# A change to a kernel

A Trainium2 kernel in raw Bass for eight cores. Each change is traced through the code before it is run; then its result is given, and at the end why.

## The inputs

From the reference program:

~~~python
kernel_name = 'mk_xattn_ffn_d4_seqx_r8_1b7636'
~~~

The reference program's inputs, by name, type and shape, before any split over the cores:

~~~text
x: float32 [8, 128, 128]
ctx_1024: float32 [8, 128, 128]
L0_xattn_in_proj_w: float32 [384, 128]
L0_xattn_in_proj_b: float32 [384]
L0_xattn_out_w: float32 [128, 128]
L0_xattn_out_b: float32 [128]
L0_ffn_ln_gamma: float32 [128]
L0_ffn_ln_beta: float32 [128]
L0_ffn_abel_w: float32 [128, 128]
L0_ffn_abel_b: float32 [128]
L0_ffn_moe_gate_w: float32 [128, 8]
L0_ffn_moe_gate_b: float32 [8]
L0_ffn_ew1: float32 [8, 128, 256]
L0_ffn_eb1: float32 [8, 256]
L0_ffn_ew2: float32 [8, 256, 128]
L0_ffn_eb2: float32 [8, 128]
L0_ffn_gens: float32 [3, 128, 128]
L0_ffn_gc_w: float32 [256, 1]
L0_ffn_gc_b: float32 [1]
L1_xattn_Wq: float32 [128, 128]
L1_xattn_bq: float32 [128]
L1_xattn_Wk: float32 [128, 128]
L1_xattn_bk: float32 [128]
L1_xattn_Wv: float32 [128, 128]
L1_xattn_bv: float32 [128]
L1_xattn_Wo: float32 [128, 128]
L1_xattn_bo: float32 [128]
L1_xattn_w1: float32 [64, 3]
L1_xattn_b1: float32 [64]
L1_xattn_w2: float32 [64, 64]
L1_xattn_b2: float32 [64]
L1_xattn_w3: float32 [1, 64]
L1_xattn_b3: float32 [1]
L1_ffn_w1: float32 [8, 512, 128]
L1_ffn_w2: float32 [8, 128, 256]
L1_ffn_router_w: float32 [8, 128]
L2_xattn_Wq: float32 [128, 128]
L2_xattn_Wk: float32 [128, 128]
L2_xattn_Wv: float32 [128, 128]
L2_xattn_Wo: float32 [128, 128]
L2_ffn_w_gate: float32 [512, 128]
L2_ffn_w_up: float32 [512, 128]
L2_ffn_w_down: float32 [128, 512]
L3_xattn_Wq: float32 [128, 512]
L3_xattn_Wkv: float32 [128, 1024]
L3_xattn_null_kv: float32 [2, 64]
L3_xattn_ln_q_g: float32 [512]
L3_xattn_ln_q_b: float32 [512]
L3_xattn_ln_out_g: float32 [512]
L3_xattn_ln_out_b: float32 [512]
L3_xattn_Wout: float32 [512, 128]
L3_ffn_gate_w: float32 [128, 8]
L3_ffn_gate_b: float32 [8]
L3_ffn_w1: float32 [8, 128, 512]
L3_ffn_b1: float32 [8, 512]
L3_ffn_w2: float32 [8, 512, 128]
L3_ffn_b2: float32 [8, 128]
~~~

## The kernel

This version passes the check below. Parts that the changes do not touch are left out, as marked.

~~~python
import concourse.bass as bass
from concourse import mybir
from contextlib import ExitStack
CORES = 8
T, D = 128, 128
NH, HD = 16, 8
GR, HG = 4, 4
E = 8
EPS = 1e-5
NEG = -1.0e30
LOG_T_MIN, LOG_T_MAX = -2.302585092994046, 2.302585092994046
LN2 = 0.6931471805599453
LOG_SCALE = -1.5 * LN2
MAGIC = 1.5 * 2.0 ** 23
LH, LD = 8, 64
INNER = LH * LD
BLOCKS = INNER // 128
# ... lines 18 to 33 left out
LOADS = [("l0_wq", "l0_bk"), ("l0_bv", "gc_b"), ("l1_wq", "l1_gate"), ("l2_wq", "null_v"), ("l2_wg", "l2_wd"),
# ... lines 35 to 48 left out
def build(nc, x_in, ctx_in, gens_in, consts_in, params_in, rows_in, moe0_in, moe1_in, moe2_in, out):
# ... lines 50 to 52 left out
    HG_SCALE = HD ** -0.5
    ctx = ExitStack()
    with ctx:
        def sb(name, shape, dt=fp32):
            return ctx.enter_context(nc.sbuf_tensor(name, shape, dt))
        def sem(name):
            return ctx.enter_context(nc.semaphore(name))
# ... lines 60 to 78 left out
        def const(name):
            at, n = CONST_AT[name]
            return consts[:, at:at + n]
# ... lines 82 to 87 left out
        ident = sb("ident", [128, 128])[:]
        mask4 = sb("mask4", [128, HG])
        identb = sb("identb", [128, 128], bf16)
# ... lines 91 to 102 left out
        xnT = sb("xnT", [D, 8, T])
# ... lines 104 to 107 left out
        Kmr = sb("Kmr", [D, HG * T], f32r)
        qTr = sb("qTr", [D, T], f32r)
        rstd_row = sb("rstd_row", [D, T])
        qscaled = sb("qscaled", [D, T])
        TILE = 32
        Vz = sb("Vz", [T, GR * (HG * TILE + HD)])
# ... lines 114 to 120 stand in the diff
        F = sb("F", [128, 3, NH])
        qsum = sb("qsum", [D, 1])
        ksum = sb("ksum", [D, 1])
# ... lines 124 to 131 stand in the diff
        lg = sb("lg", [T, 3, E])
        pr = sb("pr", [T, E])
        mx = sb("mx", [T, 3, 8])
        ix = sb("ix", [T, 3, 8], u32)
        ixf = sb("ixf", [T, 3, 2])
        eq = sb("eq", [T, 2, E])
# ... lines 138 to 142 left out
        Ein = hs[:].rearrange("p k n -> p (k n)")
# ... lines 144 to 168 left out
        km = sb("km", [128, 5, BLOCKS])
        blocks = lambda a: a.rearrange("p (j n) -> p j n", j=BLOCKS)
        qe, o3, qs, qeT, EkT, Ek, Bd = [late[:, INNER * k:INNER * (k + 1)] for k in range(3, 10)]
        weights_scaled = [qs, qe, o3]
        qeT, EkT, Bd = blocks(qeT), blocks(EkT), blocks(Bd)
        nullpart = blocks(late[:, 10 * INNER:10 * INNER + BLOCKS * LD])
        qg = late[:, 0:2 * INNER].rearrange("p (k n) -> p k n", k=2)
        gwo, V3 = blocks(wr[:, 0]), wr[:, 1]
        Bs = gjunk[:].rearrange("p k (s n) -> p (k s) n", n=LD)
# ... lines 178 to 185 left out
        bank = [ctx.enter_context(nc.psum_tensor(f"bank{i}", [128, 512], fp32)) for i in range(8)]
        xnT_at, q_at, oT_at, lg_at = slice(0, 128), slice(128, 256), slice(256, 384), slice(384, 384 + E)
        x_loaded, ctx_loaded, consts_loaded, masks_loaded, gens_loaded, rows_loaded, stored = [sem(n) for n in (
            "x_loaded", "ctx_loaded", "consts_loaded", "masks_loaded", "gens_loaded", "rows_loaded", "stored")]
        params_loaded = [sem(f"params_loaded{i}") for i in range(len(LOADS))]
        moe_loaded = [[sem(f"moe{m}_loaded{i}") for i in range(E // EXPERTS_PER_LOAD)] for m in range(3)]
        ones_made, vz_made, caus_made, bd_made, ident_made, gamma_made, gwo_made = [sem(n) for n in (
            "ones_made", "vz_made", "caus_made", "bd_made", "ident_made", "gamma_made", "gwo_made")]
        dchain, pchain = sem("dchain"), sem("pchain")
        x_ready, mv_ready, xn_ready, xnT_ps, xnT_ready = [sem(n) for n in (
            "x_ready", "mv_ready", "xn_ready", "xnT_ps", "xnT_ready")]
        kv_ps, k_ready, km_ready, v_ready = [sem(n) for n in ("kv_ps", "k_ready", "km_ready", "v_ready")]
        q_ps, q_ready, s_ps, max_ready, st_ps, exp_ready, av_done, oT_ready, out_ps = [
            sem(n) for n in ("q_ps", "q_ready", "s_ps", "max_ready", "st_ps", "exp_ready", "av_done",
# ... lines 200 to 207 stand in the diff
        high_summed, low_summed = sem("high_summed"), sem("low_summed")
        head_exp_ready, rstd_ps, rstd_row_ready, q_scaled = [sem(n) for n in (
            "head_exp_ready", "rstd_ps", "rstd_row_ready", "q_scaled")]
        centred_ready, late_ready = sem("centred_ready"), sem("late_ready")
        wgt_ready, wT_ps, wT_ready, bias_ps = [sem(n) for n in ("wgt_ready", "wT_ps", "wT_ready", "bias_ps")]
        acc_done = [sem(f"acc_done{m}") for m in range(3)]
        veps_ready, rstd_ready, ve3_ready, rs3_ready, neghalf_made = [sem(n) for n in (
            "veps_ready", "rstd_ready", "ve3_ready", "rs3_ready", "neghalf_made")]
        lg_ps, gap_ready, gap_done = sem("lg_ps"), sem("gap_ready"), sem("gap_done")
        up_ps, h_ready, down_ps = [sem(n) for n in ("up_ps", "h_ready", "down_ps")]
        abel_ps, abel_ready, xres_ready, y_ready, yT_ps, yT_ready, r_ps, gz_ready, tanh_ready = [sem(n) for n in (
            "abel_ps", "abel_ready", "xres_ready", "y_ready", "yT_ps", "yT_ready", "r_ps", "gz_ready",
            "tanh_ready")]
        wabs_ready, wtot_ps, wsc_ready, wscaled, wq_ready = [sem(n) for n in (
            "wabs_ready", "wtot_ps", "wsc_ready", "wscaled", "wq_ready")]
        xq_ready, xqT_ps, xqT_ready, asc_ready, gu_ps, gate_ready, scale_ready, hr_ready, hr_other, hq_ready, hqT_ps, hqT_ready, dn_ps = [sem(n) for n in (
            "xq_ready", "xqT_ps", "xqT_ready", "asc_ready", "gu_ps", "gate_ready", "scale_ready", "hr_ready", "hr_other", "hq_ready", "hqT_ps", "hqT_ready", "dn_ps")]
        kT3_ps, kmax_ready, ekT_ready, ek_ps, ek_ready, v3_ps, v3_ready, ctx_ps, ctx_copied, bd_ready, null_ready, null_made = [
            sem(n) for n in ("kT3_ps", "kmax_ready", "ekT_ready", "ek_ps", "ek_ready", "v3_ps", "v3_ready", "ctx_ps", "ctx_copied",
                             "bd_ready", "null_ready", "null_made")]
        lno_ps, lno_ready, q3_ps, qs_ready, qe_ready, qeT_ps, qeT_ready, o3_ps, o3_ready, o3T_ps, o3T_ready, y3_ps = [sem(n) for n in (
            "lno_ps", "lno_ready", "q3_ps", "qs_ready", "qe_ready", "qeT_ps", "qeT_ready", "o3_ps", "o3_ready", "o3T_ps", "o3T_ready", "y3_ps")]
        block = ctx.enter_context(nc.Block())
        HALVES = [slice(0, INNER // 2), slice(INNER // 2, INNER)]
        HEAD_HALVES = [slice(0, LH // 2), slice(LH // 2, LH)]
# ... lines 233 to 238 left out
        TURN = {0: 1, 1: 2, 2: 3, 3: 4, 4: 5, 6: 6, 7: 7}
        CHUNKS = [w2 // 128 for _, w2, _ in MOE_W]
        S_BANKS = [[0, 1, 2, 5], [0, 1, 2, 3], [0, 1, 2, 3]]
        UP_RING = [[0, 1], [0, 1, 5, 3], [0, 1, 2, 3]]
        DOWN_BANKS = [[2, 3, 2, 3, 2, 3, 2, 7], [6, 7, 2], [6, 7]]
        up_at = lambda m, e: bank[UP_RING[m][e % len(UP_RING[m])]]
# ... lines 245 to 253 stand in the diff
        LATE = 6
        WARM, EARLY_FILL, LATER_FILL = 9, 3, 2
        @block.sync
        def _(sp):
            def load_params(n):
                first, last = LOADS[n]
                lo, hi = PARAM_AT[first][0], sum(PARAM_AT[last])
                sp.dma_start(params[:, lo:hi], params_in[:, lo:hi]).then_inc(params_loaded[n], 16)
            def load_output_weights(K):
                lo = PARAM_AT[f"l{K}_wo"][0]
                by_tile = params_in[:, lo:lo + D].rearrange("(r s d) n -> s r d n", r=GR, s=HG)
                for s in range(HG):
                    sp.dma_start(wo_by_tile[TILE * s:TILE * (s + 1), K], by_tile[s]).then_inc(wo_loaded[K], 16)
            def load_experts(m):
                for i in range(E // EXPERTS_PER_LOAD):
                    e = slice(EXPERTS_PER_LOAD * i, EXPERTS_PER_LOAD * (i + 1))
                    place, to = experts_of([moe0, moe1, moe2][m], m), e
                    if m == 2 and i >= E // EXPERTS_PER_LOAD // 2:
                        sp.wait_ge(down_ps, E)
                        place, to = experts_of(moe0, 2), slice(e.start - E // 2, e.stop - E // 2)
# ... lines 274 to 298 left out
        def _(pool):
            steps = [0]
            def link(ins):
                steps[0] += 1
                ins.then_inc(pchain, 1)
                pool.wait_ge(pchain, steps[0])
# ... lines 305 to 317 left out
            nc.gpsimd.memset(Oz[:], 0.0).then_inc(vz_made, 1)
# ... lines 319 to 321 left out
            def value_columns(K):
# ... lines 323 to 325 left out
                nc.gpsimd.tensor_copy(head_columns[:, :, :, 0:HD], V[:, K].rearrange("p (r s d) -> p r s d", r=GR, s=HG)).then_inc(vz_ready, 1)
            def head_keys(K):
                pool.wait_ge(k_ready, K)
                pool.wait_ge(ident_made, 3)
                pool.wait_ge(st_ps, GR * K)
# ... lines 331 to 337 left out
            def linear_context():
                pool.wait_ge(ctx_copied, 2)
# ... lines 340 to 342 left out
                for s in range(2):
                    rr = slice(64 * s, 64 * s + 64)
# ... lines 345 to 369 left out
            link(nc.gpsimd.tensor_scalar(xres[:, 0], x[:], mv[:, 1, 0:1], rstd[:, 8:9], ALU.subtract, ALU.mult))
# ... lines 371 to 377 left out
            nc.gpsimd.tensor_copy(causq[:], const("causal_q"))
            nc.gpsimd.tensor_copy(causk[:], const("causal_k")).then_inc(caus_made, 1)
            head_keys(1)
            pool.wait_ge(params_loaded[2], 16)
            for a, gain in enumerate((1.0 / (T * T), -1.0 / T, 1.0 / ((T - 1) * T))):
                nc.gpsimd.tensor_scalar(w1f[:, a], par("t_w1", 64 * a, 64), gain, None, ALU.mult).then_inc(w1_made, 1)
            nc.gpsimd.tensor_scalar(bqs[:], par("l1_bq"), HG_SCALE, None, ALU.mult).then_inc(w1_made, 1)
# ... lines 385 to 390 stand in the diff
            deviation(3)
            value_columns(2)
            head_keys(2)
            linear_context()
            deviation(4)
            pool.wait_ge(params_loaded[5], 16)
            nc.gpsimd.tensor_tensor(gwo, par("l3_wo").rearrange("p (j d) -> p j d", j=BLOCKS),
                                    par("lno_g").unsqueeze(2).broadcast_to([128, BLOCKS, D]), ALU.mult).then_inc(gwo_made, 1)
# ... lines 399 to 403 left out
        def _(act):
            copy = lambda dst, src: nc.scalar.activation(dst, src, ACT.Copy)
            def norm_turned(n):
                act.wait_ge(xnT_ps, TURN[n])
                src = bank[4][:, xnT_at]
                if n in (3, 7):
                    copy(rstd_row[:], src).then_inc(centred_ready, 1)
                else:
                    copy(xnT[:, n], src).then_inc(xnT_ready, 1)
            def keys_values(K, ps):
# ... lines 414 to 416 left out
                if K == 2:
                    copy(kT[:, K], bank[ps][:, 0:128]).then_inc(k_ready, 1)
                else:
                    nc.scalar.activation(kT[:, K], bank[ps][:, 0:128], ACT.Identity, bias=par(f"l{K}_bk"),
                                         accum_out=ksum[:]).then_inc(k_ready, 1)
                values_copied(K, ps)
# ... lines 423 to 430 stand in the diff
                    copy(rstd_row[:], bank[RSTD_BANKS[2 * K]][:, 0:T]).then_inc(rstd_row_ready, 1)
                else:
                    act.wait_ge(q_ps, 1)
                if K == 1:
                    keys_values(2, 3)
                    act.wait_ge(q_scaled, 1)
                    act.wait_ge(w1_made, 4)
                    nc.scalar.activation(qT[:, 0], qscaled[:], ACT.Identity, bias=bqs[:],
# ... lines 439 to 453 stand in the diff
                        nc.scalar.activation(tmlp[:, k, :], bank[2][0:64, NH * k:NH * (k + 1)], ACT.Gelu,
                                             bias=par(f"t_b{k + 1}")[0:64]).then_inc(mlp_ready, 1)
                    act.preload_act_table(ACT.Exp)
                    act.wait_ge(logt_ready, 1)
                    act.wait_ge(ones_made, 2)
                    act.wait_ge(st_ps, 2 * GR)
                    nc.scalar.activation(tinv[:], logt[:], ACT.Exp, scale=-1.0, bias=log_gain[:]).then_inc(tinv_ready, 1)
                    act.wait_ge(tinv_ready, 1)
                    for h in range(HG):
                        nc.scalar.activation(Ex[:, T * h:T * (h + 1)], bank[ST_BANKS[1][0]][:, T * h:T * (h + 1)], ACT.Exp,
                                             scale=tinv[:, h:h + 1]).then_inc(head_exp_ready, 1)
                    for r in range(1, GR):
                        cols = slice(HG * T * r, HG * T * (r + 1))
                        act.wait_ge(ein_ready, r)
                        last = nc.scalar.activation(Ex[:, cols], Ein[:, cols], ACT.Exp)
                        last.then_inc(exp_ready, 2 if r == 1 else 1)
# ... lines 470 to 476 stand in the diff
                        nc.scalar.activation(qTr[:], src, ACT.Identity, bias=par("l0_bq")).then_inc(q_ready, 1)
                        nc.scalar.activation(qT[:, 0], src, ACT.Identity, bias=par("l0_bq")).then_inc(q_ready, 1)
                        act.wait_ge(kv_ps, 2)
                        copy(V[:, 0], bank[6][:, 0:128]).then_inc(v_ready, 1)
                        for a in range(2):
                            act.wait_ge(gen_ps, a + 1)
                            copy(gen2[:, a], bank[6 + a][:, 0:384].rearrange("p (g n) -> p g n", g=3)).then_inc(gen2_ready, 1)
                    for r in range(GR):
                        act.wait_ge(st_ps, GR * K + r + 1)
                        if K and r == 0:
                            act.wait_ge(av_done, K)
                        nc.scalar.activation(Ex[:, HG * T * r:HG * T * (r + 1)], bank[ST_BANKS[K][r]][:], ACT.Exp,
                                             scale=HG_SCALE).then_inc(exp_ready, 1)
                    if K == 0:
                        act.preload_act_table(ACT.Gelu)
            def squared_half(k, a):
                act.wait_ge(sq_ps, 2 * k + a + 1)
                return copy(pws[(k + 1) % 2][:, a], bank[6 + a][:, 0:384].rearrange("p (g n) -> p g n", g=3))
            def linear_keys():
                act.wait_ge(kmax_ready, 3)
                for j in range(BLOCKS):
                    nc.scalar.activation(EkT[:, j], bank[6][:, T * j:T * (j + 1)], ACT.Exp, bias=km[:, 1, j:j + 1],
                                         accum_out=km[:, 2, j:j + 1])
                nc.scalar.activation(km[:, 3], km[:, 0], ACT.Exp).then_inc(ekT_ready, 1)
            def experts(m):
                if m:
                    norm_turned([1, 3, 7][m])
                def router():
                    act.wait_ge(gap_ready, m + 1)
                    if m == 1:
                        nc.scalar.activation(pr[:], lg[:, 1], ACT.Exp, bias=sm[:, 1, 0:1],
                                             accum_out=sm[:, 1, 1:2]).then_inc(gap_done, 1)
                    else:
                        nc.scalar.activation(sm[:, m, 1:2], sm[:, m, 0:1], ACT.Tanh, scale=0.5).then_inc(gap_done, 1)
                if m == 0:
                    router()
                for e in range(E):
                    if m != 1 and e == 3:
# ... lines 515 to 517 left out
                        copy(wT[:], bank[4][0:E, oT_at]).then_inc(wT_ready, 1)
# ... lines 519 to 522 left out
                    if m == 1:
                        nc.scalar.activation(hg[:, e % RING], src[:, 0:256], ACT.Tanh, scale=0.5).then_inc(tanh_gate, 1)
# ... lines 525 to 541 left out
                    if m == 1 and 2 <= e < 5:
                        act.wait_ge(params_loaded[4], 16)
                        nc.scalar.activation(weights_scaled[e - 2], par(("l2_wg", "l2_wu", "l2_wd")[e - 2]), ACT.Abs,
                                             accum_out=wabs[:, e - 2:e - 1]).then_inc(wabs_ready, 1)
                if m == 1:
                    act.wait_ge(wsc_ready, 1)
                    act.wait_ge(ones_made, 3)
                    for k in range(3):
                        nc.scalar.activation(weights_scaled[k], par(("l2_wg", "l2_wu", "l2_wd")[k]), ACT.Identity, bias=magic[:],
                                             scale=wsc[:, 1, k:k + 1]).then_inc(wscaled, 1)
# ... lines 552 to 557 left out
            def bit_ffn():
# ... lines 559 to 565 left out
                nc.scalar.activation(hr[:, HALVES[1]], hh[:, HALVES[1]], ACT.Identity, bias=magic[:],
                                     scale=hsc[:, 2:3]).then_inc(hr_other, 1)
# ... lines 568 to 596 left out
        def _(dve):
            steps = [0]
            def link(ins):
                steps[0] += 1
                ins.then_inc(dchain, 1)
                dve.wait_ge(dchain, steps[0])
            def signal(ins):
                steps[0] += 1
                ins.then_inc(dchain, 1)
                return steps[0]
            mask = mask4[:].unsqueeze(2).broadcast_to([128, HG, T])
            def layer_norm(n):
# ... lines 609 to 611 left out
                if n == 6:
                    nc.vector.tensor_scalar(xn[:, n], x[:], mv[:, n, 0:1], None, ALU.subtract).then_inc(xn_ready, 1)
                    link(nc.vector.tensor_scalar(ve3[:, 2:3], mv[:, n, 1:2], EPS, EPS, ALU.add, ALU.mult))
                    return
                if n == 5:
                    nc.vector.tensor_scalar(xn[:, n], src, mv[:, n, 0:1], None, ALU.subtract).then_inc(xn_ready, 1)
                    nc.vector.tensor_scalar(veps[:, n:n + 1], mv[:, n, 1:2], EPS, None, ALU.add).then_inc(veps_ready, 1)
                    return
                shift = EPS ** 2 / (1.0 + EPS) if n == 1 else EPS
                nc.vector.tensor_scalar(veps[:, n:n + 1], mv[:, n, 1:2], shift, None, ALU.add).then_inc(veps_ready, 1)
# ... lines 622 to 625 left out
                if n in (2, 3, 4, 7):
                    nc.vector.tensor_scalar(xn[:, n], src, mv[:, n, 0:1], None, ALU.subtract).then_inc(xn_ready, 1)
                    if n == 3:
                        residual(1)
                    if n in (3, 7):
                        dve.wait_ge(rstd_ps, RSTD_ROWS[n])
                        dve.wait_ge(centred_ready, 1 if n == 3 else 2)
                        nc.vector.tensor_tensor(xnT[:, n], rstd_row[:], bank[RSTD_BANKS[n]][:, 0:T],
                                                ALU.mult).then_inc(xnT_ready, 1)
# ... lines 635 to 668 left out
            def rotation_step(k):
                dve.wait_ge(sq_ps, 2 * SQUARINGS + k)
                nc.vector.tensor_copy([rot23, rot][k][:, 0:D], bank[6][:, 0:128]).then_inc(sq_ready, 1)
                if k == 1:
                    dve.wait_ge(sq_ready, SQUARINGS + 2)
                    nc.vector.scalar_tensor_tensor(gjunk[:, 1], rot[:, 0:D], 1.0, par("gc_m"), ALU.mult, ALU.mult,
                                                   accum_out=rot[:, D:D + 1]).then_inc(sq_ready, 1)
            def attention(K):
                layer_norm(2 * K)
                if K == 0:
                    nc.vector.tensor_copy(identb[:], ident).then_inc(ident_made, 1)
                    dve.wait_ge(ident_made, 3)
# ... lines 681 to 689 stand in the diff
                        nc.vector.scalar_tensor_tensor(qscaled[:], bank[4][:, q_at], HG_SCALE, rstd_row[:], ALU.mult,
                                                       ALU.mult).then_inc(q_scaled, 1)
                    else:
# ... lines 693 to 704 stand in the diff
                    series_fourth()
                if K == 2:
                    weight_quant(0, 1, 2)
                dve.wait_ge(av_done, K + 1)
                link(nc.vector.reciprocal(rinv[:], sums_at(K)))
                nc.vector.tensor_tensor(oT[:, K], values_at(K), rinv[:], ALU.mult).then_inc(oT_ready, 1)
# ... lines 711 to 720 left out
            sums = [0]
            def masked_keys():
                dve.wait_ge(params_loaded[0], 16)
                dve.wait_ge(kv_ps, 1)
                for masked in (Kmr, Km):
                    nc.vector.scalar_tensor_tensor(masked[:].rearrange("p (s t) -> p s t", s=HG),
# ... lines 727 to 739 stand in the diff
                def maxima(r):
# ... lines 741 to 764 stand in the diff
                dve.wait_ge(tinv_ready, 1)
                for r in range(1, GR):
                    dve.wait_ge(st_ps, GR + r + 1)
                    nc.vector.tensor_tensor(Ein[:, HG * T * r:HG * T * (r + 1)].rearrange("p (s t) -> p s t", s=HG),
                                            bank[ST_BANKS[1][r]][:].rearrange("p (s t) -> p s t", s=HG),
                                            tinv[:, HG * r:HG * (r + 1)].unsqueeze(2).broadcast_to([128, HG, T]),
                                            ALU.mult).then_inc(ein_ready, 1)
            def linear_key_maxima():
                dve.wait_ge(kT3_ps, 1)
                dve.wait_ge(params_loaded[3], 16)
                nc.vector.tensor_reduce(km[:, 0], bank[6][:].rearrange("p (j t) -> p j t", j=BLOCKS), AX.X,
                                        ALU.max).then_inc(kmax_ready, 1)
            def linear_key_shift():
                dve.wait_ge(kmax_ready, 1)
                link(nc.vector.tensor_tensor(km[:, 0], km[:, 0], par("null_k"), ALU.max))
                nc.vector.tensor_scalar(km[:, 1], km[:, 0], -1.0, None, ALU.mult).then_inc(kmax_ready, 1)
                dve.wait_ge(kmax_ready, 2)
                nc.vector.tensor_tensor(km[:, 0], par("null_k"), km[:, 1], ALU.add).then_inc(kmax_ready, 1)
            def linear_sums():
                dve.wait_ge(ekT_ready, 1)
                link(nc.vector.tensor_tensor(km[:, 2], km[:, 2], km[:, 3], ALU.add))
                link(nc.vector.reciprocal(km[:, 4], km[:, 2]))
                nc.vector.tensor_scalar(km[:, 4], km[:, 4], 8.0, None, ALU.mult).then_inc(null_ready, 1)
            def experts(m):
                layer_norm([1, 3, 7][m])
                if m == 0:
                    dve.wait_ge(xnT_ps, TURN[1])
                    dve.wait_ge(gamma_made, 1)
                    nc.vector.tensor_scalar(xnT[:, 1], bank[4][:, xnT_at], gammac[:], par("ln_beta"), ALU.mult,
                                            ALU.add).then_inc(xnT_ready, 1)
# ... lines 795 to 804 left out
                if m == 0:
                    dve.wait_ge(abel_ready, 1)
                    link(nc.vector.scalar_tensor_tensor(gjunk[:, 0], abel[:, 0], 1.0, par("gc_a"), ALU.mult, ALU.mult,
                                                        accum_out=gz[:, 0:1]))
# ... lines 809 to 882 left out
            def top_softmax(m, first, second):
                weights, inverse, total = lg[:, m], sm[:, m, 2:3], sm[:, m, 1:2]
# ... lines 885 to 929 left out
            def quant_scales(sc, guard, ready=None):
                link(nc.vector.tensor_scalar(sc[:, 1:2], sc[:, 0:1], guard, 1.0 / 127.0, ALU.max, ALU.mult))
                inverse = nc.vector.reciprocal(sc[:, 2:3], sc[:, 1:2])
# ... lines 933 to 937 left out
            def bit_ffn():
# ... lines 939 to 954 left out
                for i, c in enumerate(HALVES):
                    dve.wait_ge(gate_ready, i + 1)
                    last = nc.vector.scalar_tensor_tensor(hh[:, c], bank[1][:, c], asc[:, 5:6], hgate[:, c], ALU.mult, ALU.mult)
# ... lines 958 to 972 left out
            def linear_attention():
                layer_norm(6)
                dve.wait_ge(params_loaded[5], 16)
                heads = lambda a: a.rearrange("p (h d) -> p h d", h=LH)
# ... lines 977 to 982 left out
                for i, c in enumerate(HALVES):
                    last = nc.vector.scalar_tensor_tensor(qg[:, 0, c], bank[i][:, c], mv3[:, 0, 0:1], par("lnq_g")[:, c],
# ... lines 985 to 1001 left out
                for i, h in enumerate(HEAD_HALVES):
                    dve.wait_ge(o3_ps, i + 1)
                    nc.vector.tensor_tensor(heads(o3)[:, h], heads(bank[O3_BANKS[i]][:])[:, h],
                                            qh[:, 2, h].unsqueeze(2).broadcast_to([T, LH // 2, LD]), ALU.mult).then_inc(o3_ready, 1)
# ... lines 1006 to 1030 left out
        def _(pe):
# ... lines 1032 to 1036 left out
            def turn_norm(n):
                pe.wait_ge(xn_ready, n + 1)
                nc.tensor.transpose(bank[4][:, xnT_at], xn[:, n], ident).then_inc(xnT_ps, 1)
# ... lines 1040 to 1043 left out
            def attention(K):
                g = GR * K
                turn_norm(2 * K)
                if K == 0:
                    keep_clock(EARLY_FILL)
# ... lines 1049 to 1051 left out
                else:
                    keep_clock(1, 5)
                    scale_row(2 * K)
                pe.wait_ge(xnT_ready, TURN[2 * K])
                mm(bank[4][:, q_at], par(f"l{K}_wq"), xnT[:, 2 * K], start=True, stop=True).then_inc(q_ps, 1)
                if K == 1:
                    keep_clock(4, 5)
                if K == 0:
                    pe.wait_ge(params_loaded[FIRST_VALUES], 16)
                    mm(bank[6][:, 0:128], ctxT[:], par("l0_wv"), start=True, stop=True).then_inc(kv_ps, 1)
                    keep_clock(LATER_FILL)
# ... lines 1063 to 1065 left out
                def scores(r):
                    rr = slice(32 * r, 32 * r + 32)
                    dst = bank[S_BANKS[K][r]]
                    left, right = (qT[:, 0], Km) if K == 1 else (qTr, Kmr)
                    mm(dst[:], left[rr], right[rr], start=K < 2, stop=True).then_inc(s_ps, 1)
                def scores_turned(*groups):
                    for s in range(HG):
                        cols = slice(T * s, T * (s + 1))
                        for r in groups:
                            rr = slice(32 * r, 32 * r + 32)
# ... lines 1076 to 1092 stand in the diff
                    if K != 1 or r:
                        pe.wait_ge(exp_ready, g + r + 1)
                    def onto(dst, s, left, first):
                        tile, h = slice(TILE * s, TILE * (s + 1)), HG * r + s
                        return mm(dst[tile], left, Ex[:, T * h:T * (h + 1)], start=first, stop=True, skip_group_check=True)
                    for s in range(HG):
                        if K == 1 and r == 0:
                            pe.wait_ge(head_exp_ready, s + 1)
                        onto(values_at(K), s, Vz[:, TILE * (HG * r + s):TILE * (HG * r + s + 1)], r == 0)
                    for s in range(HG):
                        last = onto(sums_at(K), s, Oz[:, TILE * r:TILE * (r + 1)], False)
                    if r == GR - 1:
                        last.then_inc(av_done, 1)
                if K < 2:
                    pe.wait_ge(q_ready, 2 * K + 1)
                    pe.wait_ge(km_ready, 2 * K + 1)
# ... lines 1109 to 1126 stand in the diff
                        mm(hidden, w1f[0:1, 2], neghalf[0:1].broadcast_to([1, NH]), start=k == 0, stop=False)
                    pe.wait_ge(feat_ready, 1)
                    mm(hidden, w1f[:, 0], F[:, 0], start=False, stop=False)
                    mm(hidden, w1f[:, 1], negF[:], start=False, stop=False)
                    pe.wait_ge(feat_ready, 2)
                    mm(hidden, w1f[:, 2], F[:, 2], start=False, stop=True).then_inc(mlp_ps, 1)
                    pe.wait_ge(mlp_ready, 1)
                    mm(bank[2][0:64, NH:2 * NH], par("t_w2")[0:64], tmlp[:, 0], start=True, stop=True).then_inc(mlp_ps, 1)
                    mm(bank[3][:, 0:NH], ones[0:1], par("t_b3")[0:1].broadcast_to([1, NH]), start=True, stop=False)
                    pe.wait_ge(mlp_ready, 2)
                    mm(bank[3][:, 0:NH], par("t_w3")[0:64], tmlp[:, 1], start=False, stop=True).then_inc(mlp_ps, 1)
                    pe.wait_ge(ek_ready, 1)
# ... lines 1139 to 1145 stand in the diff
                elif K == 0:
                    for r in range(GR):
                        scores(r)
                    pe.wait_ge(gens_loaded, 16)
                    pe.wait_ge(v_ready, 1)
                    product_half(gen, gen, 6, 0).then_inc(gen_ps, 1)
                    pe.wait_ge(q_ready, 2)
                    pe.wait_ge(km_ready, 2)
                    scores_turned(0, 1)
                    pe.wait_ge(gen2_ready, 1)
                    for k in range(3):
                        last = nc.tensor.transpose(bank[7][:, 128 * k:128 * (k + 1)], gen2[:, 0, k, :], ident)
                    last.then_inc(gen_ps, 1)
                    less_maxima(0)
                    less_maxima(1)
                    scores_turned(2, 3)
                    less_maxima(2)
                    less_maxima(3)
                    for r in range(GR):
# ... lines 1165 to 1167 left out
                else:
                    pe.wait_ge(q_ready, 4)
                    pe.wait_ge(km_ready, 5)
                    for r in range(GR):
# ... lines 1172 to 1174 left out
                    scores_turned(*range(GR))
# ... lines 1176 to 1192 left out
                mm(out_of(K), oT[:, K], wo_by_tile[:, K], start=False, stop=True).then_inc(out_ps, 1)
# ... lines 1194 to 1200 left out
            def keep_clock(n, ps=7):
                for _ in range(n):
                    mm(bank[ps][:, 0:128], ones[:], ones[:], start=True, stop=True)
# ... lines 1204 to 1242 left out
            def experts(m):
# ... lines 1244 to 1265 left out
                def up(e):
# ... lines 1267 to 1271 left out
                    for c in range(w1 // 128):
                        cols = slice(128 * c, 128 * (c + 1))
# ... lines 1274 to 1352 left out
            def linear_attention():
# ... lines 1354 to 1367 left out
                for j in range(BLOCKS):
                    cols = slice(128 * j, 128 * (j + 1))
# ... lines 1370 to 1381 left out
                for j in range(BLOCKS):
                    cols = slice(128 * j, 128 * (j + 1))
# ... lines 1384 to 1420 left out
def kernel(**inputs):
# ... lines 1422 to 1474 left out
    def first(w1):
# ... lines 1476 to 1497 left out
~~~

## The check

Each version is built for the chip and then run in the instruction-level simulator with its race detector on. The run must end, and the outputs must be finite and agree with the reference within bounds. A version can fail by a data race, a semaphore race, a deadlock, NaN or inf, wrong values, a read of memory that it has not written, or a refusal by the build. The simulator fills memory that was never written with NaN and refuses most reads of bytes that still belong to an earlier tile.

## Change 1, to the kernel above

~~~diff
--- before.py
+++ after.py
@@ -114,7 +114,8 @@
         Oz = sb("Oz", [T, GR * (TILE + HD)])
         head_columns = Vz[:].rearrange("p (r n) -> p r n", r=GR)[:, :, 0:HG * TILE].rearrange("p r (s n) -> p r s n", s=HG)
         one_columns = Oz[:].rearrange("p (r n) -> p r n", r=GR)[:, :, 0:HD]
-        negmb = sb("negmb", [T, 2, NH], bf16)
+        negmb = sb("negmb", [T, 3, NH], bf16)
+        neg_rest = sb("neg_rest", [T, NH], bf16)
         Ex = sb("Ex", [T, NH * T])
         rinv = sb("rinv", [D, T])
         oT = sb("oT", [D, 3, T])
@@ -124,8 +125,7 @@
         negF = sb("negF", [T, NH])
         w1f = sb("w1f", [128, 3, 64])
         bqs = sb("bqs", [D, 1])
-        zsum = sb("zsum", [T, 2, NH])
-        zrec = sb("zrec", [T, 3, NH])
+        weight_squares = sb("weight_squares", [128, 1])
         tmlp = sb("tmlp", [64, 2, NH])
         logt = sb("logt", [128, NH])
         tinv = sb("tinv", [128, NH])
@@ -200,8 +200,8 @@
                              "oT_ready", "out_ps")]
         vz_ready, tanh_gate = sem("vz_ready"), sem("tanh_gate")
         wo_loaded = [sem(f"wo_loaded{K}") for K in range(3)]
-        negF_ready, w1_made, stat_ready, stat_half, feat_ready, mlp_ps, mlp_ready, logt_ready, tinv_ready, ein_ready = [sem(n) for n in (
-            "negF_ready", "w1_made", "stat_ready", "stat_half", "feat_ready", "mlp_ps", "mlp_ready", "logt_ready", "tinv_ready", "ein_ready")]
+        negF_ready, w1_made, stat_ready, square_ready, stat_ps, feat_ready, mlp_ps, mlp_ready, logt_ready, tinv_ready, ein_ready = [sem(n) for n in (
+            "negF_ready", "w1_made", "stat_ready", "square_ready", "stat_ps", "feat_ready", "mlp_ps", "mlp_ready", "logt_ready", "tinv_ready", "ein_ready")]
         gen_ps, gen2_ready, lift_ready, mid_ready, pw_summed, pw_turned, pw_ready, sq_ps, sq_ready = [sem(n) for n in (
             "gen_ps", "gen2_ready", "lift_ready", "mid_ready", "pw_summed", "pw_turned", "pw_ready", "sq_ps", "sq_ready")]
         turn_ready = sem("turn_ready")
@@ -245,9 +245,11 @@
         down_at = lambda m, e: bank[DOWN_BANKS[m][e % len(DOWN_BANKS[m])]][:, 0:D]
         AV_BANKS = [2, 2, 1]
         values_at, sums_at = [lambda K, i=i: bank[AV_BANKS[K]][:, T * i:T * (i + 1)] for i in range(2)]
+        stat_at = [bank[1][:, 0:T], bank[3][:, 0:T]]
+        LINEAR_CTX = 0
         OUT_BANKS = [3, 5, 5]
         out_of = lambda K: bank[OUT_BANKS[K]][:, 0:D]
-        ST_BANKS = [[3, 4, 0, 1], [7, 5, 4, 0], [6, 7, 5, 4]]
+        ST_BANKS = [[3, 4, 0, 1], [7, 5, 4, 6], [6, 7, 5, 4]]
         RSTD_BANKS = {2: 0, 3: 6, 4: 5, 7: 6}
         RSTD_ROWS = {2: 1, 3: 2, 4: 3, 7: 4}
         LAG = [2, 3, 2]
@@ -385,6 +387,11 @@
             deviation(2)
             pool.wait_ge(sq_ready, SQUARINGS + 2)
             nc.gpsimd.memset(Bd, 0.0).then_inc(bd_made, 1)
+            for r in range(GR):
+                heads = slice(HG * r, HG * (r + 1))
+                pool.wait_ge(negF_ready, r + 1)
+                link(nc.gpsimd.tensor_copy(negmb[:, 1, heads], negF[:, heads]))
+                nc.gpsimd.tensor_tensor(neg_rest[:, heads], negF[:, heads], negmb[:, 1, heads], ALU.subtract).then_inc(max_ready, 1)
             pool.wait_ge(null_ready, 1)
             nc.gpsimd.tensor_tensor(nullpart, km[:, 3].unsqueeze(2).broadcast_to([128, BLOCKS, LD]),
                                     par("null_v").unsqueeze(1).broadcast_to([128, BLOCKS, LD]), ALU.mult).then_inc(null_made, 1)
@@ -423,8 +430,7 @@
             def values_copied(K, ps):
                 copy(V[:, K], bank[ps][:, 128:256]).then_inc(v_ready, 1)
             def attention(K):
-                if K != 1:
-                    norm_turned(2 * K)
+                norm_turned(2 * K)
                 src = bank[4][:, q_at]
                 if K:
                     act.wait_ge(rstd_ps, RSTD_ROWS[2 * K])
@@ -439,15 +445,10 @@
                                          accum_out=qsum[:]).then_inc(q_ready, 1)
                     linear_keys()
                     for r in range(GR):
-                        act.wait_ge(negF_ready, r + 1)
-                        for h in range(HG * r, HG * (r + 1)):
-                            if h == NH - 2:
-                                last.then_inc(stat_half, 1)
-                            last = nc.scalar.activation(Ein[:, T * h:T * (h + 1)],
-                                                        bank[S_BANKS[1][r]][:, T * (h % HG):T * (h % HG + 1)],
-                                                        ACT.Exp, bias=negF[:, h:h + 1],
-                                                        accum_out=zsum[:, 0, h:h + 1])
-                        last.then_inc(stat_ready, 1)
+                        act.wait_ge(st_ps, GR + r + 1)
+                        nc.scalar.activation(Ex[:, HG * T * r:HG * T * (r + 1)], bank[ST_BANKS[1][r]][:], ACT.Exp).then_inc(stat_ready, 1)
+                    nc.scalar.activation(Ein[:, HG * T * (GR - 1):], bank[ST_BANKS[1][GR - 1]][:], ACT.Exp,
+                                         scale=2.0).then_inc(stat_ready, 1)
                     act.preload_act_table(ACT.Gelu)
                     for k in range(2):
                         act.wait_ge(mlp_ps, k + 1)
@@ -470,7 +471,7 @@
                     act.wait_ge(ctx_ps, 1)
                     for s in range(2):
                         rr = slice(64 * s, 64 * s + 64)
-                        copy(Bs[rr], bank[6][rr].rearrange("p (j e) -> p j e", j=BLOCKS)[:, :, rr]).then_inc(ctx_copied, 1)
+                        copy(Bs[rr], bank[LINEAR_CTX][rr].rearrange("p (j e) -> p j e", j=BLOCKS)[:, :, rr]).then_inc(ctx_copied, 1)
                 else:
                     if K == 0:
                         act.wait_ge(params_loaded[0], 16)
@@ -681,9 +682,8 @@
                     masked_keys()
                 if K:
                     if K == 1:
-                        dve.wait_ge(xnT_ps, TURN[2])
-                        nc.vector.tensor_copy(xnT[:, 2], bank[4][:, xnT_at]).then_inc(xnT_ready, 1)
                         linear_key_maxima()
+                        linear_key_shift()
                     dve.wait_ge(rstd_row_ready, K)
                     dve.wait_ge(q_ps, K + 1)
                     if K == 1:
@@ -693,12 +693,11 @@
                         nc.vector.tensor_tensor(qTr[:], bank[4][:, q_at], rstd_row[:], ALU.mult).then_inc(q_ready, 1)
                         nc.vector.tensor_tensor(qT[:, 1], bank[4][:, q_at], rstd_row[:], ALU.mult).then_inc(q_ready, 1)
                 if K == 1:
-                    linear_key_shift()
                     statistics()
                 else:
                     for r in range(GR):
                         dve.wait_ge(s_ps, GR * K + r + 1)
-                        nc.vector.tensor_reduce(negmb[:, K // 2, HG * r:HG * (r + 1)],
+                        nc.vector.tensor_reduce(negmb[:, K, HG * r:HG * (r + 1)],
                                                 bank[S_BANKS[K][r]][:].rearrange("p (s t) -> p s t", s=HG), AX.X, ALU.max,
                                                 negate=True).then_inc(max_ready, 1)
                 if K == 0:
@@ -727,13 +726,6 @@
                                                    bank[3][:, 0:128].unsqueeze(1).broadcast_to([D, HG, T]), par("l0_bk"), mask,
                                                    ALU.add, ALU.mult).then_inc(km_ready, 1)
             def statistics():
-                def squares(first, end):
-                    dve.wait_ge(stat_half, 1) if end == NH - 2 else dve.wait_ge(stat_ready, (end - 1) // HG + 1)
-                    for h in range(first, end):
-                        e = Ein[:, T * h:T * (h + 1)]
-                        last = nc.vector.scalar_tensor_tensor(Ex[:, T * h:T * (h + 1)], e, 1.0, e, ALU.mult, ALU.mult,
-                                                              accum_out=zsum[:, 1, h:h + 1])
-                    return last
                 dve.wait_ge(q_ready, 3)
                 dve.wait_ge(k_ready, 1)
                 nc.vector.tensor_scalar(F[:, 0], const("ind16"), qsum[:], ksum[:], ALU.mult, ALU.mult).then_inc(feat_ready, 1)
@@ -741,24 +733,24 @@
                     dve.wait_ge(s_ps, GR + r + 1)
                     nc.vector.tensor_reduce(negF[:, HG * r:HG * (r + 1)], bank[S_BANKS[1][r]][:].rearrange("p (s t) -> p s t", t=T),
                                             AX.X, ALU.max, negate=True).then_inc(negF_ready, 1)
-                maxima(0)
-                maxima(1)
-                maxima(2)
-                squares(0, HG)
-                maxima(3)
-                squares(HG, 2 * HG)
-                squares(2 * HG, 3 * HG)
-                squares(NH - HG, NH - 2)
-                dve.wait_ge(stat_ready, GR)
-                inverse = signal(nc.vector.reciprocal(zrec[:, 0], zsum[:, 0]))
-                squares(NH - 2, NH - 1)
-                dve.wait_ge(dchain, inverse)
-                signal(nc.vector.tensor_tensor(zrec[:, 1], zrec[:, 0], zrec[:, 0], ALU.mult))
-                link(squares(NH - 1, NH))
-                nc.vector.tensor_tensor(F[:, 2], zsum[:, 1], zrec[:, 1], ALU.mult).then_inc(feat_ready, 1)
+                for r in range(GR):
+                    maxima(r)
+                for r in range(GR - 1):
+                    cols = slice(HG * T * r, HG * T * (r + 1))
+                    dve.wait_ge(stat_ready, r + 1)
+                    nc.vector.tensor_tensor(Ein[:, cols], Ex[:, cols], Ex[:, cols], ALU.mult).then_inc(square_ready, 1)
+                dve.wait_ge(stat_ps, 1)
+                link(nc.vector.reciprocal(rinv[:], stat_at[0]))
+                dve.wait_ge(stat_ps, 2)
+                link(nc.vector.tensor_tensor(oT[:, 1], stat_at[1], rinv[:], ALU.mult))
+                link(nc.vector.scalar_tensor_tensor(oT[:, 1], oT[:, 1], 1.0, rinv[:], ALU.mult, ALU.mult,
+                                                    accum_out=weight_squares[:]))
+                nc.vector.tensor_scalar(F[:, 2].rearrange("p (r s) -> p r s", r=GR),
+                                        const("ind16").rearrange("p (s r) -> p r s", r=GR), weight_squares[:], 1.0 / HD,
+                                        ALU.mult, ALU.mult).then_inc(feat_ready, 1)
                 linear_sums()
                 dve.wait_ge(ek_ps, 1)
-                nc.vector.tensor_copy(Ek, bank[6][:]).then_inc(ek_ready, 1)
+                nc.vector.tensor_copy(Ek, bank[LINEAR_CTX][:]).then_inc(ek_ready, 1)
                 dve.wait_ge(mlp_ps, 3)
                 nc.vector.tensor_scalar(logt[:], bank[3][:, 0:NH], LOG_T_MIN, LOG_T_MAX, ALU.max,
                                         ALU.min).then_inc(logt_ready, 1)
@@ -1076,17 +1068,20 @@
                             mm(bank[ST_BANKS[K][r]][:, cols], Km[rr, cols], qT[rr, K // 2], start=K < 2 and s == 0,
                                stop=True, skip_group_check=True)
                 def less_maxima(r):
-                    if K == 1:
-                        pe.wait_ge(negF_ready, r + 1)
-                    else:
-                        pe.wait_ge(max_ready, GR * (K // 2) + r + 1)
+                    pe.wait_ge(max_ready, GR * K + r + 1)
                     dst = bank[ST_BANKS[K][r]]
                     for s in range(HG):
                         h = HG * r + s
-                        shift, unit = (negF[:, h:h + 1], ident) if K == 1 else (negmb[:, K // 2, h:h + 1], identb[:])
-                        last = mm(dst[:, T * s:T * (s + 1)], shift.broadcast_to([T, T]), unit,
-                                  start=False, stop=True, skip_group_check=True)
+                        for shift in [negmb[:, K]] + [neg_rest[:]] * (K == 1):
+                            last = mm(dst[:, T * s:T * (s + 1)], shift[:, h:h + 1].broadcast_to([T, T]), identb[:],
+                                      start=False, stop=True, skip_group_check=True)
                     last.then_inc(st_ps, 1)
+                def head_sums(r, i, of):
+                    for s in range(HG):
+                        tile, h = slice(TILE * s, TILE * (s + 1)), HG * r + s
+                        last = mm(stat_at[i][tile], Oz[:, TILE * r:TILE * (r + 1)], of[:, T * h:T * (h + 1)], start=r == 0,
+                                  stop=True, skip_group_check=True)
+                    return last
                 def values(r):
                     if r == 0:
                         pe.wait_ge(vz_ready, K + 1)
@@ -1109,18 +1104,25 @@
                 if K == 1:
                     for r in range(GR):
                         scores(r)
-                    scores_turned(0, 1, 2)
                     pe.wait_ge(ekT_ready, 1)
+                    scores_turned(*range(GR))
+                    for r in range(GR):
+                        less_maxima(r)
+                        if r == 2:
+                            pe.wait_ge(stat_ready, 1)
+                            head_sums(0, 0, Ex)
                     for j in range(BLOCKS):
-                        last = nc.tensor.transpose(bank[6][:, 128 * j:128 * (j + 1)], EkT[:, j], ident)
+                        last = nc.tensor.transpose(bank[LINEAR_CTX][:, 128 * j:128 * (j + 1)], EkT[:, j], ident)
                     last.then_inc(ek_ps, 1)
-                    less_maxima(0)
-                    pe.wait_ge(stat_ready, 1)
-                    scores_turned(3)
                     for r in range(1, GR):
-                        less_maxima(r)
-                    pe.wait_ge(stat_ready, 3)
-                    keep_clock(1, 1)
+                        pe.wait_ge(stat_ready, r + 1)
+                        last = head_sums(r, 0, Ex)
+                        if r == GR - 1:
+                            last.then_inc(stat_ps, 1)
+                        pe.wait_ge(square_ready, r)
+                        head_sums(r - 1, 1, Ein)
+                    pe.wait_ge(stat_ready, GR + 1)
+                    head_sums(GR - 1, 1, Ein).then_inc(stat_ps, 1)
                     pe.wait_ge(w1_made, 3)
                     hidden = bank[2][0:64, 0:NH]
                     for k in range(2):
@@ -1139,7 +1141,7 @@
                     pe.wait_ge(v3_ready, 1)
                     for j in range(BLOCKS):
                         cols = slice(128 * j, 128 * (j + 1))
-                        last = mm(bank[6][:, cols], Ek[:, cols], V3[:, cols], start=True, stop=True)
+                        last = mm(bank[LINEAR_CTX][:, cols], Ek[:, cols], V3[:, cols], start=True, stop=True)
                     last.then_inc(ctx_ps, 1)
                     for r in range(GR):
                         values(r)
~~~

### Trace

1. Hunks in order.
 - `negmb` grows from 2 to 3 rows; `neg_rest` [T,16] bf16 is new. `zsum` and `zrec` go; `weight_squares` [128,1] comes.
 - Semaphores: `stat_half` goes; `square_ready` and `stat_ps` come.
 - Banks: `stat_at` is bank 1 and bank 3, columns 0:128. `LINEAR_CTX` is bank 0. `ST_BANKS[1]` becomes [7,5,4,6].
 - Pool: a loop splits `negF` into `negmb[:,1]` plus `neg_rest` and increments `max_ready`.
 - ACT: `norm_turned(2)` now runs here; the statistics exps read the turned banks into `Ex`, and a fifth writes the last quarter of `Ein`; `Bs` is copied from bank 0.
 - DVE: the xnT copy goes, `linear_key_shift` moves up, `negmb` is indexed by K, and `statistics` is rewritten.
 - PE: `less_maxima` waits `GR*K+r+1` and uses bf16 shifts; `head_sums` is new; the K=1 sequence is reordered.

2. Space and semaphores. Per partition, `negmb` adds 32 bytes, `neg_rest` 32 and `weight_squares` 4, against 128+192 removed, so SBUF shrinks. One more semaphore is used; the total cannot be formed from the printed lines.

3. `xnT_ready`. `TURN[2]` is 3. The increments are 1 (ACT), 2 (DVE, n=1), and now 3 (ACT, `copy(xnT[:, n], src)`). ACT waits `xnT_ps` 3 first. PE waits `xnT_ready` 3 before the query matmul writes bank 4. Does ACT need DVE for it? Only for the `layer_norm(2)` behind `xnT_ps` 3: the copy precedes every `rstd_ps`, `q_scaled` and `kmax_ready` wait. The removed DVE wait served only the removed copy.

4. `linear_key_shift` moved before `rstd_row_ready`. It needs only `kmax_ready` 1 from its own engine and `null_k`, under the `params_loaded[3]` wait. The counts still run 1, 2, 3, and ACT's `linear_keys` waits 3. No cycle results.

5. `max_ready`. K=0: DVE increments to 4, and PE waits 1..4. K=1: Pool increments to 8, and PE waits 5..8. K=2: DVE increments to 12, and PE waits 9..12. Can Pool's fifth land while PE still waits for 4? Pool waits `negF_ready` 1, DVE made that after `s_ps` 5, and PE issued s_ps 5 after its K=0 waits. Can DVE's ninth meet PE's wait for 8? It follows `s_ps` 9, from PE after K=1. Both are ordered.

6. Pool placement. The loop stands behind `pool.wait_ge(sq_ready, SQUARINGS + 2)`. Previously Pool was not needed to finish `statistics`, so a late `sq_ready` would now close a cycle. The callers of `rotation_step` are left out; `series_fourth()` is in DVE attention and nothing printed puts the rotation after `statistics`. No printed line makes the cycle. Within the loop, `link` makes `tensor_copy` complete before the subtraction reads `negmb[:,1,heads]`, which covers the Trainium skill's GPSIMD warning that consecutive Pool instructions are no barrier. Both operands are SBUF, legal for Pool.

7. K=1 deadlock trace. PE: scores 0..3 give `s_ps` 5..8, then `ekT_ready` (ACT after kmax 3), then all turned scores. `less_maxima(0)` waits max_ready 5: Pool, from DVE `maxima(0)`. It gives `st_ps` 5, ACT gives `stat_ready` 1. After `less_maxima(2)`, PE waits stat_ready 1, already reachable. `less_maxima(3)` gives st_ps 8. Loop r=1: stat_ready 2, then square_ready 1. r=2: 3 and 2. r=3: 4, `stat_ps` 1, then square_ready 3. Last: stat_ready 5 (four exps plus the scale-2.0 exp), `stat_ps` 2. DVE does four maxima, squares behind stat_ready 1, 2, 3, then waits stat_ps 1 and 2. All counts are met.

8. Banks before reuse.
 - Bank 6: ACT's `linear_keys` reads end before `ekT_ready` on a strict FIFO engine, and PE waits for that before `scores_turned(3)` writes it. DVE's read preceded kmax.
 - Bank 4: q was read by `q_scaled`, which leads to `q_ready` 3, waited by PE.
 - Bank 1: first `head_sums` follows max_ready 7, so `maxima(1)` is done.
 - Bank 3: written first at r=1, after max_ready 8, so `maxima(3)` is done.
 - Bank 0: transposes also follow max_ready 8; the context matmuls follow `ek_ready`.
 - Bank 2: `hidden` follows max_ready 8.
 - Bank 3 again: `bank[3][:, 0:NH]` comes after `feat_ready` 2, after DVE read `stat_at[1]`.

9. Later reuse. Does `UP_RING[1]` write bank 0 under ACT's `Bs` copies? The experts need `xnT[:,3]`, which needs `centred_ready` from ACT, later in ACT's FIFO than the copies. Does `scale_row(3)` write bank 6 under DVE's `Ein` product? `ein_ready` 3 leads to `exp_ready`, which PE's `values(3)` awaited. Both close.

10. Accumulation bits. `head_sums` has M=32 at partitions 32s, so each s owns a quadrant; `start=r==0` clears that quadrant once, and r=1..3 add. By the Trainium skill's PSUM page, zero regions are bank × quadrant, so this is sound. In `scores_turned` the start at s=0 clears the bank and the two shift matmuls add, in issue order.

11. Layout of the sums. Ones in `Oz` sit at columns 40r..40r+7; the window 32r..32r+31 shows them at 8r..8r+7. Row 32s+8r+d therefore holds head 4r+s. For r=0, s=1: row 32, head 1. `ind16` is taken as p//8 indicators, as F[:,0] uses it: row 32 has column 4. The view `(s r) -> r s` puts column 4s+r=4 at output 4r+s=1. For r=3, s=2: row 88, column 11, output 14, the right head. Eight equal rows are undone by `1.0 / HD`. The accumulator sums `Σe²/Z²` over queries, matching the old total over partitions.

12. Precision. The shift is bf16 plus a bf16 remainder, and is the same for every key of a query, so its error cancels in Z and in e². Scores less their maxima stay near or below 0, so Z is about 1 or more and the reciprocal is finite.

13. SBUF reuse. `Ex` is written by ACT after st_ps 5, past PE's K=0 values. DVE's second `Ein` write follows `tinv_ready`, which hangs on mlp_ps 3, after PE's `head_sums`. `Ex` for the final exps has the same chain. `rinv` and `oT[:,1]` steps are linked, and so is `weight_squares` before its scalar read. `negF` as a matmul operand follows max_ready 8, hence negF_ready 4. `Oz` was already awaited in K=0.

14. Operand legality. `Oz` and `Ex` are fp32. `Ein` views `hs`, whose declaration is left out; it now feeds a matmul beside fp32 `Oz`. That dtype cannot be settled here. DVE's `oT` product takes one PSUM and one SBUF input, which is allowed.

15. Weighing. No fault stands. The riskiest new access is `head_sums(0, 0, Ex)` into bank 1 while DVE may still be on `maxima(3)`; `pe.wait_ge(max_ready, GR * K + r + 1)` at r=2 closes it. Residual doubts are the unseen dtype of `hs` and the unseen place of the rotation. The forecast is a pass.

Verdict before the run: it passes the check (chance of passing: 80 in 100).

### Result

The version passed the check. It also gave the right result on a Trainium2 chip.

## Why change 1 passed

A near version failed with a data race:

~~~text
PsumBankConflict: PSUM bank conflict (core 0): DVE READ(bank1) and the earlier PE WRITE(bank1) both use PSUM bank 1, partitions 0-31, and nothing orders them: the earlier instruction is PE instruction #277 and engine DVE is only synchronized with PE instructions through #272.
Prior Instruction I-1325 :  PE Matmult wait:S[stat_ready]>=5 out=[dt.float32@bank1_set+128:[[512, 32], [1, 128]]] in=[dt.float32@hs_set+1536:[[2048, 128], [1, 128]], dt.float32@Oz_set+96:[[160, 128], [1, 32]]] start_tensor_calc=False stop_tensor_calc=True tile_size=(128, 32) tile_position=(0, 0) 
[cut]
~~~

From that version to this one:

~~~diff
--- before.py
+++ after.py
@@ -246,5 +246,5 @@
         AV_BANKS = [2, 2, 1]
         values_at, sums_at = [lambda K, i=i: bank[AV_BANKS[K]][:, T * i:T * (i + 1)] for i in range(2)]
-        stat_at = [bank[1][:, T * i:T * (i + 1)] for i in range(2)]
+        stat_at = [bank[1][:, 0:T], bank[3][:, 0:T]]
         LINEAR_CTX = 0
         OUT_BANKS = [3, 5, 5]
@@ -1080,5 +1080,5 @@
                     for s in range(HG):
                         tile, h = slice(TILE * s, TILE * (s + 1)), HG * r + s
-                        last = mm(stat_at[i][tile], Oz[:, TILE * r:TILE * (r + 1)], of[:, T * h:T * (h + 1)], start=r == 0 and i == 0,
+                        last = mm(stat_at[i][tile], Oz[:, TILE * r:TILE * (r + 1)], of[:, T * h:T * (h + 1)], start=r == 0,
                                   stop=True, skip_group_check=True)
                     return last
~~~

The easiest place to break is DVE's first read of the head sums, `link(nc.vector.reciprocal(rinv[:], stat_at[0]))`, released by `dve.wait_ge(stat_ps, 1)`. PE gives that count with the last `head_sums(3, 0, Ex)` matmul. It then issues `head_sums(2, 1, Ein)` and, after `stat_ready` 5, `head_sums(3, 1, Ein)`. DVE waits for none of these eight matmuls before it reads.

With `stat_at = [bank[1][:, 0:T], bank[3][:, 0:T]]` they write bank 3, while DVE reads bank 1. The second sum is read only after `stat_ps` 2.

The near version put both sums in bank 1, in different columns. Its message names PE #277 with DVE synchronized through #272: four matmuls for r=2, then the first for r=3. The operands agree: `hs_set+1536` is 128 × 12, head 12; `Oz_set+96` is 32 × 3; `bank1_set+128` is the second half. The DVE instruction is cut off; it is likely that reciprocal. The rule comes from the message and the PSUM page of the Trainium skill: accesses are kept apart by bank and quadrant, not by column.

Separate banks also need separate starts, so `start=r==0` now clears bits for both sums; in one bank a second start would have cleared the first sum's bits.

Bank 3's last reader, `maxima(3)`, is finished by `max_ready` 8.

The trace in hindsight. The forecast was right, but the trace never tested the decisive pair: DVE reading `stat_at[0]` while PE goes on with the second sum. For banks 1 and 3, Step 8 cleared only the earlier readers and the later write of `bank[3][:, 0:NH]`.

Step 15 is false: "into bank 1 while DVE may still be on `maxima(3)`", closed at r=2. `maxima(3)` reads bank 3, and the r=2 wait is for `max_ready` 7, which covers `maxima(0)` to `maxima(2)`.

Step 6 is false: "Pool was not needed to finish `statistics`". `statistics` waits for `mlp_ps` 3, and PE first waits for Pool's `w1_made` 3.

The pass settles Step 6's open cycle for this build. The near message prints `dt.float32@hs_set`, which settles Step 14's dtype. Step 13's "`Oz` was already awaited in K=0" and Step 11's `ind16` layout rested on left-out lines.

To carry over. When a PE result is split into two sums and another engine starts reading the first on its own count, list the PE writes issued after that count and before PE waits for that read, and check that none lands in the same PSUM bank and quadrant, whatever the columns. If the sums move to separate banks, check that each gets its own start.
